# A change to a kernel

A Trainium2 kernel in raw Bass. Each change is traced through the code before it is run; then its result is given, and at the end why.

## The kernel

This version passes the check below.

~~~python
import concourse.bass as bass
from concourse import mybir
from contextlib import ExitStack
BATCH, FEATURES, D = 2048, 27, 128
SMALL_VOCAB = 1000
ONEHOT_TABLES = 11
HALF, TILE = 256, 128
HALVES = BATCH // HALF
FIRST, LAST = 0, HALVES - 1
PAD = 32
GROUP = 4
J = HALF // GROUP
PG = FEATURES - 1
PAIRS = FEATURES * PG // 2
CHUNK_AT = (0, 120, 231, 351)
CHUNKS = tuple(b - a for a, b in zip(CHUNK_AT, CHUNK_AT[1:]))
CHUNK = max(CHUNKS)
H1, H2 = 512, 256
HIGH, LOW = 0, 1
def is_half(i, h):
    return isinstance(i, int) and i == h
def slots(vocabs):
    onehot = [f for f in range(FEATURES) if vocabs[f] == SMALL_VOCAB][:ONEHOT_TABLES]
    gathered = [f for f in range(FEATURES) if f not in onehot]
    return gathered, onehot
def pair_rows(order):
    rows = []
    for f in range(1, FEATURES):
        for g in range(f):
            a, b = max(order[f], order[g]), min(order[f], order[g])
            rows.append(D + a * (a - 1) // 2 + b)
    return rows
def pair_reads():
    reads = []
    for n in range(PG):
        at = n * (n + 1) // 2
        c = [at < edge for edge in CHUNK_AT[1:]].index(True)
        cuts = (0, 16, n + 1) if n + 1 in (17, 19, 23) else (0, n + 1)
        for a, b in zip(cuts, cuts[1:]):
            reads.append((n, c, at - CHUNK_AT[c] + a, a, b))
    return reads
def dlrm_tower(nc, bottom, ids, ids_onehot, tables, w_bottom_a, w_pairs, w_bottom_b, b1, w2, b2, w3, scratch, out):
    fp32, fp32r, i32 = mybir.dt.float32, mybir.dt.float32r, mybir.dt.int32
    ALU = mybir.AluOpType
    ACT = mybir.ActivationFunctionType
    gathered, onehot = slots([t.shape[0] for t in tables])
    NG, NO = len(gathered), len(onehot)
    VB = 8
    VP = SMALL_VOCAB // VB
    VP_A = VP // 16 * 16
    FQ = 4
    TQ = (NG + FQ - 1) // FQ
    RAWS = 5
    units = [tuple(range(q, min(q + 2, NO))) for q in range(0, NO, 2)]
    VS = 2
    parts = [(n, v0) for n in range(len(units)) for v0 in range(0, VB, VS)]
    ID_SLOTS = 3
    HOT_SLOTS = 4
    assert len(units) == 6 and len(parts) % HOT_SLOTS == 0 and TQ == 4 and VP <= 128
    plan = ([("hot", 0), ("hot", 1), ("tile", 0, 0), ("hot", 2), ("tile", 0, 1), ("hot", 3), ("tile", 0, 2), ("hot", 4),
             ("tile", 0, 3), ("hot", 5)] + [("tile", 1, u) for u in range(TQ)])
    BUILDS = len(plan)
    BUILD_BANKS, GRAM_BANKS = 2, 4
    banks = [use[1] % BUILD_BANKS if use[0] == "hot" else
             BUILD_BANKS + use[2] % GRAM_BANKS if use[1] == 0 else (use[2] + len(units)) % BUILD_BANKS for use in plan]
    def bank_slots(u):
        return range(u * FQ, min((u + 1) * FQ, NG))
    def nth(*use):
        return plan.index(use)
    HOTS = len(parts)
    HOTS_INSIDE = HOTS - len(units)
    def parts_of(n):
        return [a for a in range(HOTS) if parts[a][0] == n]
    def ends_unit(a):
        return a == parts_of(parts[a][0])[-1]
    def inside_before(a):
        return len([b for b in range(a) if not ends_unit(b)])
    EARLY = 2
    JT = TILE // GROUP
    DUO = GROUP // 2
    STRIP = DUO * PAD
    GB = JT // 4
    GRAMS = 4
    GM = STRIP + DUO * FEATURES - 1
    EB = JT // 2
    GR = (GROUP - 1) * PAD + PG
    RB = 4
    RG = (PG + RB - 1) // RB
    M1, M2 = H1 // 128, H2 // 128
    reads = pair_reads()
    SOME_READS = 8
    CHUNK_READS = [len([r for r in reads if r[1] == c]) for c in range(3)]
    DENSE = M1 + M2 + 1
    TAIL = RG + 3
    def use_1(i, m):
        return (TAIL if is_half(i, LAST) else 0) + m
    def use_2(i, m):
        return use_1(i, M1 + m)
    def use_y(i):
        return use_1(i, M1 + M2)
    ctx = ExitStack()
    with ctx:
        def sb(name, shape, dt):
            return ctx.enter_context(nc.sbuf_tensor(name, shape, dt))
        def sem(name):
            return ctx.enter_context(nc.semaphore(name))
        KIB = 1024
        arena_at = (nc.sbuf_base + 31) // 32 * 32
        arena = sb("arena", [128, 20 * KIB // 4], fp32)
        weight_arena_at = (nc.sbuf_base + 31) // 32 * 32
        weight_arena = sb("weight_arena", [128, 14 * KIB // 4], fp32)
        def in_arena(name, shape, dt, at):
            return nc.alloc_sbuf_tensor_at(name, shape, dt, offset=arena_at + at)
        def in_weight_arena(name, shape, dt, at):
            return nc.alloc_sbuf_tensor_at(name, shape, dt, offset=weight_arena_at + at)
        raw = in_arena("raw", [128, RAWS, VB * D], fp32, 0)
        gram = in_arena("gram", [GM, 2, DUO, PG, JT], fp32, 0)
        gram_end = in_arena("gram_end", [GR, PG, J], fp32, 0)
        packed = in_arena("packed", [J, GROUP, PAIRS], fp32, 13 * KIB // 2)
        pairX = in_arena("pairX", [CHUNK, 3, HALF], fp32, 13 * KIB)
        h2 = in_arena("h2", [128, M2, HALF], fp32, 16 * KIB)
        y = in_arena("y", [1, HALF], fp32, 18 * KIB)
        w1p_raw = in_weight_arena("w1p_raw", [CHUNK, 3, H1], fp32, 0)
        w1b_raw = in_weight_arena("w1b_raw", [128, H1], fp32, 6 * KIB)
        w1b_more = in_weight_arena("w1b_more", [128, H1], fp32, 12 * KIB)
        pairT = in_weight_arena("pairT", [CHUNK, 2, 3, HALF], fp32r, 0)
        h1 = in_weight_arena("h1", [128, M1, HALF], fp32, 6 * KIB)
        embT = sb("embT", [128, HALF, FEATURES], fp32)
        rows = sb("rows", [128, 2, NG * D], fp32)
        idx = sb("idx", [128, BATCH // TILE, FEATURES], i32)
        table = sb("table", [128, NO, 2, VB * D], fp32r)
        id_raw = sb("id_raw", [128, ID_SLOTS, 2, HALF], i32)
        hot = sb("hot", [128, HOT_SLOTS, VS, 2, HALF], fp32r)
        vocab_i = sb("vocab_i", [128, VB], i32)
        vocab = sb("vocab", [128, VB], fp32)
        ident = sb("ident", [128, 128], fp32)
        bot = sb("bot", [128, HALF], fp32)
        botT = sb("botT", [128, 2, HALF], fp32r)
        w1p = sb("w1p", [CHUNK, 2, 3, H1], fp32r)
        w1b = sb("w1b", [128, 2, H1], fp32r)
        w2s = sb("w2s", [128, M1, H2], fp32)
        w3s = sb("w3s", [128, M2], fp32)
        b1s = sb("b1s", [128, M1], fp32)
        b2s = sb("b2s", [128, M2], fp32)
        ps_build = [ctx.enter_context(nc.psum_tensor(f"ps_build{i}", [128, 512], fp32)) for i in range(BUILD_BANKS)]
        ps_gram = [ctx.enter_context(nc.psum_tensor(f"ps_gram{i}", [128, 1024], fp32)) for i in range(2)]
        ps_dense = [ctx.enter_context(nc.psum_tensor(f"ps_dense{i}", [128, 512], fp32)) for i in range(2)]
        consts_made = sem("consts_made")
        weights_in = sem("weights_in")
        idx_in = [sem(f"idx_in{s}") for s in range(2)]
        rows_in = [[sem(f"rows_in{t}_{u}") for u in range(TQ)] for t in range(2)]
        raw_in = [sem(f"raw_in{s}") for s in range(RAWS)]
        id_in = [sem(f"id_in{s}") for s in range(ID_SLOTS)]
        bot_in = sem("bot_in")
        gram_out = sem("gram_out")
        pairs_in = [sem(f"pairs_in{c}") for c in range(3)]
        table_high = sem("table_high")
        table_low = sem("table_low")
        w1b_added = sem("w1b_added")
        weights_high = sem("weights_high")
        weights_low = sem("weights_low")
        loads_begun = sem("loads_begun")
        gathers_begun = sem("gathers_begun")
        hot_made = sem("hot_made")
        hot_used = sem("hot_used")
        built = sem("built")
        emb_done = sem("emb_done")
        grammed = [sem(f"grammed{b}") for b in range(2)]
        gram_dve = sem("gram_dve")
        gram_act = sem("gram_act")
        densed = sem("densed")
        bot_high = sem("bot_high")
        bot_low = sem("bot_low")
        pair_high = sem("pair_high")
        pair_low = sem("pair_low")
        h1_made = sem("h1_made")
        dense_act = sem("dense_act")
        pack_dve = sem("pack_dve")
        pack_act = sem("pack_act")
        dve_step = sem("dve_step")
        id_shifted = sem("id_shifted")
        out_done = sem("out_done")
        WEIGHT_LOADS = 7
        TILE_OUT = 16 * GROUP
        def gram_piece(t, b):
            src = gram_banks[b][0:GM, 0:GB * DUO * PG].rearrange("p (g c) -> p c g", g=GB)
            return gram[:, t].rearrange("p k n j -> p (k n) j")[:, :, b * GB:(b + 1) * GB], src
        def end_piece(t, b):
            src = gram_banks[2 * t + b][0:GR, 0:EB * PG].rearrange("p (g n) -> p n g", n=PG)
            return gram_end[:, :, t * JT + b * EB:t * JT + (b + 1) * EB], src
        gram_banks = [b[:, h * 512:(h + 1) * 512] for b in ps_gram for h in (0, 1)]
        all_banks = ps_dense + gram_banks + ps_build
        def build_at(s):
            return (ps_build + gram_banks)[banks[s]]
        def dense_at(i, w):
            ring = all_banks if is_half(i, LAST) else ps_dense
            return ring[w % len(ring)]
        def pack_pieces(u):
            for n in range(u * RB, min((u + 1) * RB, PG)):
                f = n + 1
                at = f * (f - 1) // 2
                src = dense_at(LAST, u)[0:J, (n % RB) * 128:(n % RB + 1) * 128]
                yield packed[0:J, :, at:at + f], src.rearrange("p (k g) -> p k g", k=GROUP)[:, :, 0:f]
        block = ctx.enter_context(nc.Block())
        @block.sync
        def _(sp):
            def load_idx(s, t0, t1):
                src = ids.rearrange("(t p) f -> p t f", p=TILE)
                sp.dma_start(idx[:, t0:t1, :], src[:, t0:t1, :]).then_inc(idx_in[s], 16)
            def load_ids(at, n):
                unit = units[n]
                src = ids_onehot[unit[0]:unit[-1] + 1, bass.ds(at, HALF)]
                s = n % ID_SLOTS
                sp.dma_start(id_raw[:, s, 0:len(unit), :],
                             src.unsqueeze(0).broadcast_to([128, len(unit), HALF])).then_inc(id_in[s], 16)
            def load_bottom(at):
                sp.dma_start(bot[:, :], bottom[:, bass.ds(at, HALF)]).then_inc(bot_in, 16)
            def load_table(q):
                src = tables[onehot[q]].rearrange("(p v) d -> p (v d)", v=VB)
                sp.dma_start(raw[0:VP_A, q % RAWS, :], src[0:VP_A, :]).then_inc(raw_in[q % RAWS], 16)
                sp.dma_start(raw[VP_A:VP, q % RAWS, :], src[VP_A:VP, :]).then_inc(raw_in[q % RAWS], 16)
            def store(i, at):
                sp.wait_ge(dense_act, (M2 + 1) * (i + 1))
                sp.sem_inc(loads_begun, 1)
                sp.dma_start(out[bass.ds(at, HALF), :].rearrange("b o -> o b"), y[:, :]).then_inc(out_done, 16)
            def next_ids(i, m, at, n):
                sp.wait_ge(hot_made, HOTS * i + parts_of(m)[-1] + 1)
                sp.sem_inc(loads_begun, 1)
                load_ids(at, n)
            def next_bottom(i, at):
                sp.wait_ge(bot_low, i)
                sp.sem_inc(loads_begun, 1)
                load_bottom(at)
            def write_gram(i, t):
                sp.wait_ge(gram_dve, GRAMS * i + 2 * (t + 1))
                sp.wait_ge(gram_act, GRAMS * i + 2 * (t + 1))
                sp.sem_inc(loads_begun, 1)
                for k in range(GROUP):
                    row = k // DUO * STRIP + k % DUO * FEATURES
                    src = gram[row:row + PG, t, k % DUO, :, :].rearrange("p n j -> p (n j)")
                    sp.dma_start(scratch[t * GROUP + k, :, :, :].rearrange("r n j -> r (n j)"), src).then_inc(gram_out, 16)
            def read_pairs(i, some):
                if 0 in some:
                    sp.wait_ge(gram_out, TILE_OUT * 2 * (i + 1))
                    sp.sem_inc(loads_begun, 1)
                src = scratch.rearrange("g r n j -> r g n j")
                for s in some:
                    n, c, p, a, b = reads[s]
                    sp.dma_start(pairX[p:p + b - a, c, :].rearrange("p (g j) -> p g j", j=JT),
                                 src[a:b, :, n, :]).then_inc(pairs_in[c], 16)
            def half(i, at, more=True):
                next_ids(i, 0, at, 3)
                write_gram(i - 1, 1)
                next_ids(i, 1, at, 4)
                read_pairs(i - 1, range(SOME_READS))
                next_ids(i, 2, at, 5)
                read_pairs(i - 1, range(SOME_READS, len(reads)))
                if more:
                    next_ids(i, 3, at + HALF, 0)
                next_bottom(i, at)
                if more:
                    next_ids(i, 4, at + HALF, 1)
                    next_ids(i, 5, at + HALF, 2)
                    write_gram(i, 0)
                store(i - 1, at - HALF)
            load_idx(0, 0, 1)
            load_ids(0, 0)
            load_table(0)
            load_ids(0, 1)
            load_table(1)
            load_table(2)
            load_ids(0, 2)
            load_table(3)
            load_idx(1, 1, BATCH // TILE)
            load_table(4)
            for q in range(RAWS, NO):
                sp.wait_ge(table_low, q - RAWS + 1)
                sp.sem_inc(loads_begun, 1)
                load_table(q)
                if q == 6:
                    next_ids(0, 0, 0, 3)
                if q == 8:
                    next_ids(0, 1, 0, 4)
                if q == 9:
                    next_ids(0, 2, 0, 5)
            load_bottom(0)
            next_ids(0, 3, HALF, 0)
            next_ids(0, 4, HALF, 1)
            next_ids(0, 5, HALF, 2)
            write_gram(0, 0)
            half(1, HALF)
            with sp.Fori(2, LAST) as i:
                half(i, sp.snap(i * HALF))
            half(LAST, LAST * HALF, False)
            store(LAST, LAST * HALF)
            sp.wait_ge(out_done, 16 * HALVES)
        @block.gpsimd
        def _(pool):
            nc.gpsimd.iota(vocab_i[:, :], pattern=[[1, VB]], base=0, channel_multiplier=VB).then_inc(consts_made, 1)
            nc.gpsimd.memset(ident[:, :], 0.0).then_inc(consts_made, 1)
            pool.wait_ge(consts_made, 2)
            nc.gpsimd.affine_select(out=ident[:, :], in_=ident[:, :], compare_op=ALU.not_equal, fill=1.0, base=0,
                                    pattern=[[-1, 128]], channel_multiplier=1).then_inc(consts_made, 1)
            def gather(i, t):
                for u in range(TQ):
                    if i > 0:
                        pool.wait_ge(built, BUILDS * (i - 1) + nth("tile", t, u) + 1)
                    pool.sem_inc(gathers_begun, 1)
                    for s in bank_slots(u):
                        f = gathered[s]
                        nc.gpsimd.indirect_dma_start(
                            rows[:, t, s * D:(s + 1) * D], None, tables[f],
                            bass.IndirectOffsetOnAxis(idx[:, 2 * i + t, f:f + 1], 0)).then_inc(rows_in[t][u], 16)
            pool.wait_ge(idx_in[0], 16)
            gather(0, 0)
            pool.wait_ge(idx_in[1], 16)
            gather(0, 1)
            for i in range(1, HALVES):
                for t in range(2):
                    gather(i, t)
        @block.vector
        def _(dve):
            def low_part(dst, whole, high):
                return nc.vector.tensor_tensor(dst, whole, high.bitcast(fp32), ALU.subtract)
            def split_table(q):
                dve.wait_ge(table_high, q + 1)
                low_part(table[0:VP, q, LOW, :], raw[0:VP, q % RAWS, :], table[0:VP, q, HIGH, :]).then_inc(table_low, 1)
            def make_hot(i, a):
                n, v0 = parts[a]
                w = len(units[n])
                shifted = id_raw[0:VP, n % ID_SLOTS, 0:w, :].bitcast(fp32)
                if v0 == 0:
                    s = n % ID_SLOTS
                    per_half = len(range(s, len(units), ID_SLOTS))
                    dve.wait_ge(id_in[s], 16 * (per_half * i + n // ID_SLOTS + 1))
                    nc.vector.tensor_scalar(shifted, id_raw[0:VP, n % ID_SLOTS, 0:w, :], vocab[0:VP, 0:1], None,
                                            ALU.subtract).then_inc(id_shifted, 1)
                    dve.wait_ge(id_shifted, len(units) * i + n + 1)
                if a >= HOT_SLOTS or not is_half(i, FIRST):
                    h, used = (i, a - HOT_SLOTS) if a >= HOT_SLOTS else (i - 1, a - HOT_SLOTS + HOTS)
                    if ends_unit(used):
                        dve.wait_ge(built, BUILDS * h + nth("hot", parts[used][0]) + 1)
                    else:
                        dve.wait_ge(hot_used, HOTS_INSIDE * h + inside_before(used) + 1)
                for v in range(VS):
                    last = nc.vector.tensor_scalar(hot[0:VP, a % HOT_SLOTS, v, 0:w, :], shifted, float(v0 + v), None,
                                                   ALU.is_equal)
                last.then_inc(hot_made, 1)
            def empty_gram(i, t):
                if t == 0 and not is_half(i, FIRST):
                    dve.wait_ge(gram_out, TILE_OUT * 2 * i)
                if is_half(i, LAST):
                    dve.wait_ge(grammed[0], GRAMS * LAST + t + 1)
                    nc.vector.tensor_copy(*end_piece(t, 0)).then_inc(gram_dve, 1)
                else:
                    for n in range(2):
                        dve.wait_ge(grammed[0], GRAMS * i + 2 * t + n + 1)
                        nc.vector.tensor_copy(*gram_piece(t, 2 * n + 0)).then_inc(gram_dve, 1)
            def bottom_low(i):
                dve.wait_ge(bot_high, i + 1)
                low_part(botT[:, LOW, :], bot[:, :], botT[:, HIGH, :]).then_inc(bot_low, 1)
            def pairs_low(i, c):
                n = CHUNKS[c]
                dve.wait_ge(pair_high, 3 * i + c + 1)
                whole = dense_at(i, RG + c)[0:n, 0:HALF] if is_half(i, LAST) else pairX[0:n, c, :]
                low_part(pairT[0:n, LOW, c, :], whole, pairT[0:n, HIGH, c, :]).then_inc(pair_low, 1)
            def add_w1b():
                dve.wait_ge(weights_in, 16 * WEIGHT_LOADS)
                nc.vector.tensor_tensor(w1b_raw[:, :], w1b_raw[:, :], w1b_more[:, :], ALU.add).then_inc(w1b_added, 1)
            def split_weights():
                dve.wait_ge(weights_high, 1)
                low_part(w1p[:, LOW, :, :], w1p_raw[:, :, :], w1p[:, HIGH, :, :]).then_inc(weights_low, 1)
                dve.wait_ge(weights_high, 2)
                low_part(w1b[:, LOW, :], w1b_raw[:, :], w1b[:, HIGH, :]).then_inc(weights_low, 1)
            def half(i, more=True):
                for a in range(HOT_SLOTS, HOTS):
                    make_hot(i, a)
                    if a == HOT_SLOTS + 1:
                        bottom_low(i - 1)
                    if is_half(i, FIRST + 1) and a == HOTS - 4:
                        add_w1b()
                if is_half(i, FIRST + 1):
                    split_weights()
                for c in range(3):
                    pairs_low(i - 1, c)
                grams(i, more)
            def grams(i, more=True):
                for t in range(2):
                    empty_gram(i, t)
                    for a in ((0, 1), (2, 3))[t] if more else ():
                        make_hot(i + 1, a)
            dve.wait_ge(consts_made, 1)
            nc.vector.tensor_copy(vocab[:, :], vocab_i[:, :]).then_inc(dve_step, 1)
            dve.wait_ge(dve_step, 1)
            for n, unit in enumerate(units):
                for a in parts_of(n):
                    make_hot(FIRST, a)
                for q in unit:
                    split_table(q)
            grams(FIRST)
            half(1)
            with dve.Fori(2, LAST) as i:
                half(i)
            half(LAST, False)
            bottom_low(LAST)
            for u in range(0, RG, 2):
                dve.wait_ge(densed, DENSE * LAST + u + 1)
                for dst, src in pack_pieces(u):
                    last = nc.vector.tensor_copy(dst, src)
                last.then_inc(pack_dve, 1)
            for c in range(3):
                pairs_low(LAST, c)
        @block.scalar
        def _(act):
            def load_weights():
                for dst, src in ((w1b_raw[:, :], w_bottom_a), (w1b_more[:, :], w_bottom_b),
                                 (w1p_raw[:, :, :], w_pairs.rearrange("(c p) h -> p c h", c=3)),
                                 (w2s[:, :, :], w2.rearrange("(c p) h -> p c h", p=128)),
                                 (w3s[:, :], w3), (b1s[:, :], b1), (b2s[:, :], b2)):
                    act.dma_start(dst, src).then_inc(weights_in, 16)
            def split_table(q):
                act.wait_ge(raw_in[q % RAWS], 32 * (q // RAWS + 1))
                nc.scalar.copy(table[0:VP, q, HIGH, :], raw[0:VP, q % RAWS, :]).then_inc(table_high, 1)
            def split_weights(n):
                if n == 1:
                    act.wait_ge(weights_in, 16 * WEIGHT_LOADS)
                    nc.scalar.copy(w1p[:, HIGH, :, :], w1p_raw[:, :, :]).then_inc(weights_high, 1)
                if n == 3:
                    act.wait_ge(w1b_added, 1)
                    nc.scalar.copy(w1b[:, HIGH, :], w1b_raw[:, :]).then_inc(weights_high, 1)
                if n == 4:
                    act.wait_ge(weights_low, 2)
            def emb_hot(i, p):
                s = nth("hot", p)
                act.wait_ge(built, BUILDS * i + s + 1)
                n = len(units[p])
                src = build_at(s)[:, 0:n * HALF].rearrange("p (q b) -> p b q", q=n)
                f = NG + units[p][0]
                nc.scalar.copy(embT[:, :, f:f + n], src).then_inc(emb_done, 1)
            def emb_tile(i, t, u):
                s = nth("tile", t, u)
                n = len(bank_slots(u))
                act.wait_ge(built, BUILDS * i + s + 1)
                src = build_at(s)[:, 0:n * 128].rearrange("p (f b) -> p b f", f=n)
                nc.scalar.copy(embT[:, t * TILE:(t + 1) * TILE, u * FQ:u * FQ + n], src).then_inc(emb_done, 1)
            def empty_gram(i, t):
                if t == 0 and not is_half(i, FIRST):
                    act.wait_ge(gram_out, TILE_OUT * 2 * i)
                if is_half(i, LAST):
                    act.wait_ge(grammed[1], GRAMS * LAST + t + 1)
                    nc.scalar.copy(*end_piece(t, 1)).then_inc(gram_act, 1)
                else:
                    for n in range(2):
                        act.wait_ge(grammed[1], GRAMS * i + 2 * t + n + 1)
                        nc.scalar.copy(*gram_piece(t, 2 * n + 1)).then_inc(gram_act, 1)
            def bottom_high(i):
                act.wait_ge(bot_in, 16 * (i + 1))
                nc.scalar.copy(botT[:, HIGH, :], bot[:, :]).then_inc(bot_high, 1)
            def pairs_high(i, c):
                n = CHUNKS[c]
                if is_half(i, LAST):
                    act.wait_ge(densed, DENSE * i + RG + c + 1)
                    whole = dense_at(i, RG + c)[0:n, 0:HALF]
                else:
                    act.wait_ge(pairs_in[c], 16 * CHUNK_READS[c] * (i + 1))
                    whole = pairX[0:n, c, :]
                nc.scalar.copy(pairT[0:n, HIGH, c, :], whole).then_inc(pair_high, 1)
            def layer1(i, m):
                w = use_1(i, m)
                act.wait_ge(densed, DENSE * i + w + 1)
                bank = dense_at(i, w)[:, 0:HALF]
                nc.scalar.activation(h1[:, m, :], bank, ACT.Relu, bias=b1s[:, m:m + 1]).then_inc(h1_made, 1)
            def layer2(i, m):
                w = use_2(i, m)
                act.wait_ge(densed, DENSE * i + w + 1)
                nc.scalar.activation(h2[:, m, :], dense_at(i, w)[:, 0:HALF], ACT.Relu,
                                     bias=b2s[:, m:m + 1]).then_inc(dense_act, 1)
            def layer3(i):
                w = use_y(i)
                act.wait_ge(densed, DENSE * i + w + 1)
                if not is_half(i, FIRST):
                    act.wait_ge(out_done, 16 * i)
                bank = dense_at(i, w)[0:1, 0:HALF]
                if is_half(i, LAST):
                    nc.scalar.copy(y[:, :].rearrange("p (j k) -> p k j", k=GROUP),
                                   bank.rearrange("p (k j) -> p k j", k=GROUP)).then_inc(dense_act, 1)
                else:
                    nc.scalar.copy(y[:, :].rearrange("p (t j k) -> p t k j", t=2, k=GROUP),
                                   bank.rearrange("p (t k j) -> p t k j", t=2, k=GROUP)).then_inc(dense_act, 1)
            def features(i, dense=None):
                for use in plan[0:BUILDS - TQ + EARLY]:
                    if use[0] == "hot":
                        emb_hot(i, use[1])
                        if is_half(i, FIRST + 1):
                            split_weights(use[1])
                    else:
                        emb_tile(i, use[1], use[2])
                    if use == ("hot", 0) and dense is not None:
                        bottom_high(dense)
            def first_tile(i, dense=None):
                if dense is not None:
                    for c in range(3):
                        pairs_high(dense, c)
                empty_gram(i, 0)
            def second_rows(i, dense=None):
                if dense is not None:
                    layer1(dense, 0)
                    layer1(dense, 1)
                emb_tile(i, 1, 2)
                if dense is not None:
                    layer1(dense, 2)
                    layer1(dense, 3)
                    layer2(dense, 0)
                    layer2(dense, 1)
                emb_tile(i, 1, 3)
                if dense is not None:
                    layer3(dense)
            def half(i, dense):
                features(i, dense)
                first_tile(i, dense)
                second_rows(i, dense)
                empty_gram(i, 1)
            for q in range(4):
                split_table(q)
            emb_hot(FIRST, 0)
            split_table(4)
            split_table(5)
            emb_hot(FIRST, 1)
            emb_tile(FIRST, 0, 0)
            split_table(6)
            split_table(7)
            emb_hot(FIRST, 2)
            emb_tile(FIRST, 0, 1)
            split_table(8)
            split_table(9)
            load_weights()
            emb_hot(FIRST, 3)
            emb_tile(FIRST, 0, 2)
            split_table(10)
            emb_hot(FIRST, 4)
            emb_tile(FIRST, 0, 3)
            emb_hot(FIRST, 5)
            for u in range(EARLY):
                emb_tile(FIRST, 1, u)
            first_tile(FIRST)
            second_rows(FIRST)
            empty_gram(FIRST, 1)
            half(1, 0)
            with act.Fori(2, LAST) as i:
                half(i, i - 1)
            half(LAST, LAST - 1)
            bottom_high(LAST)
            for u in range(1, RG, 2):
                act.wait_ge(densed, DENSE * LAST + u + 1)
                for dst, src in pack_pieces(u):
                    last = nc.scalar.copy(dst, src)
                last.then_inc(pack_act, 1)
            for c in range(3):
                pairs_high(LAST, c)
            for m in range(M1):
                layer1(LAST, m)
            for m in range(M2):
                layer2(LAST, m)
            layer3(LAST)
        @block.tensor
        def _(pe):
            def build_bank(i, s):
                same = [n for n in range(BUILDS) if banks[n] == banks[s]]
                if s > same[0]:
                    pe.wait_ge(emb_done, BUILDS * i + same[same.index(s) - 1] + 1)
                elif not is_half(i, FIRST):
                    pe.wait_ge(emb_done, BUILDS * (i - 1) + same[-1] + 1)
                    if banks[s] >= BUILD_BANKS:
                        pe.wait_ge(gram_dve, GRAMS * i)
                        pe.wait_ge(gram_act, GRAMS * i)
                return build_at(s)
            def dense_bank(i, w):
                if is_half(i, LAST):
                    freed = w - len(all_banks)
                    if w == 0:
                        pe.wait_ge(dense_act, (M2 + 1) * i)
                    if 0 <= freed < RG:
                        pe.wait_ge(pack_act if freed % 2 else pack_dve, freed // 2 + 1)
                    elif RG <= freed < TAIL:
                        pe.wait_ge(pair_low, 3 * i + freed - RG + 1)
                elif w < 2:
                    if not is_half(i, FIRST):
                        pe.wait_ge(dense_act, (M2 + 1) * i - w)
                elif w < 2 + M1:
                    pe.wait_ge(h1_made, M1 * i + w - 1)
                else:
                    pe.wait_ge(dense_act, (M2 + 1) * i + 1)
                return dense_at(i, w)
            def onehot_unit(i, n):
                s = nth("hot", n)
                bank = build_bank(i, s)
                for a in parts_of(n):
                    v0 = parts[a][1]
                    if is_half(i, FIRST) and v0 == 0:
                        pe.wait_ge(table_low, units[n][-1] + 1)
                    pe.wait_ge(hot_made, HOTS * i + a + 1)
                    for q in range(len(units[n])):
                        for v in range(VS):
                            row = (v0 + v) * D
                            for bits in (HIGH, LOW):
                                last = nc.tensor.matmul(bank[:, q * HALF:(q + 1) * HALF],
                                                        table[0:VP, units[n][q], bits, row:row + D],
                                                        hot[0:VP, a % HOT_SLOTS, v, q, :],
                                                        start=(v0 == v == q == bits == 0),
                                                        stop=(v0 == VB - VS and v == VS - 1 and bits == LOW),
                                                        skip_group_check=True)
                    last.then_inc(built if ends_unit(a) else hot_used, 1)
            def transpose_tile(i, t, u):
                pe.wait_ge(rows_in[t][u], 16 * len(bank_slots(u)) * (i + 1))
                bank = build_bank(i, nth("tile", t, u))
                for f, s in enumerate(bank_slots(u)):
                    last = nc.tensor.transpose(bank[:, f * 128:(f + 1) * 128], rows[:, t, s * D:(s + 1) * D], ident[:, :])
                last.then_inc(built, 1)
            def pair_products(i, t):
                pe.wait_ge(emb_done, BUILDS * i + (BUILDS if t else BUILDS - TQ))
                for b in range(4):
                    if t == 1 and b % 2 == 0:
                        pe.wait_ge(gram_dve, GRAMS * i + b // 2 + 1)
                    if t == 1 and b % 2 == 1:
                        pe.wait_ge(gram_act, GRAMS * i + b // 2 + 1)
                    for g in range(GB):
                        for q in range(2):
                            at = t * TILE + (b * GB + g) * GROUP + q * DUO
                            x = embT[:, at:at + DUO, :]
                            last = nc.tensor.matmul(
                                gram_banks[b][STRIP * q:STRIP * q + GM - STRIP, g * DUO * PG:(g + 1) * DUO * PG],
                                x.rearrange("p k g -> p (k g)")[:, 0:GM - STRIP], x[:, :, 1:FEATURES],
                                start=True, stop=True, tile_position=(0, STRIP * q))
                    last.then_inc(grammed[b % 2], 1)
            def end_products(t):
                pe.wait_ge(emb_done, BUILDS * LAST + (BUILDS if t else BUILDS - TQ))
                for b in range(2):
                    for g in range(EB):
                        for k in range(GROUP):
                            x = embT[:, t * TILE + (b * EB + g) * GROUP + k, :]
                            last = nc.tensor.matmul(gram_banks[2 * t + b][PAD * k:PAD * k + PG, g * PG:(g + 1) * PG],
                                                    x[:, 0:PG], x[:, 1:FEATURES], start=True, stop=True,
                                                    tile_position=(0, PAD * k))
                    last.then_inc(grammed[b], 1)
            def split_product(bank, w, x, first=False, end=False):
                for m, (a, b) in enumerate(((HIGH, HIGH), (HIGH, LOW), (LOW, HIGH))):
                    last = nc.tensor.matmul(bank, w(a), x(b), start=(first and m == 0), stop=(end and m == 2))
                return last
            def layer1_bottom(i, m):
                if m == 0:
                    pe.wait_ge(bot_low, i + 1)
                if m == 0 and is_half(i, FIRST):
                    pe.wait_ge(weights_low, 2)
                split_product(dense_bank(i, use_1(i, m))[:, 0:HALF], lambda a: w1b[:, a, m * 128:(m + 1) * 128],
                              lambda b: botT[:, b, :], first=True)
            def layer1_pairs(i, m):
                for c in range(3):
                    n = CHUNKS[c]
                    if m == 0:
                        pe.wait_ge(pair_low, 3 * i + c + 1)
                    last = split_product(dense_at(i, use_1(i, m))[:, 0:HALF],
                                         lambda a: w1p[0:n, a, c, m * 128:(m + 1) * 128],
                                         lambda b: pairT[0:n, b, c, :], end=(c == 2))
                last.then_inc(densed, 1)
            def layer2(i, m, chunks=range(M1)):
                w = use_2(i, m)
                bank = dense_bank(i, w) if 0 in chunks else dense_at(i, w)
                cols = slice(m * 128, (m + 1) * 128)
                for c in chunks:
                    if m == 0:
                        pe.wait_ge(h1_made, M1 * i + c + 1)
                    last = nc.tensor.matmul(bank[:, 0:HALF], w2s[:, c, cols], h1[:, c, :], start=(c == 0), stop=(c == M1 - 1))
                if M1 - 1 in chunks:
                    last.then_inc(densed, 1)
            def layer3(i):
                bank = dense_bank(i, use_y(i))
                for c in range(M2):
                    pe.wait_ge(dense_act, (M2 + 1) * i + c + 1)
                    last = nc.tensor.matmul(bank[0:1, 0:HALF], w3s[:, c:c + 1], h2[:, c, :],
                                            start=(c == 0), stop=(c == M2 - 1))
                last.then_inc(densed, 1)
            def relayout():
                pe.wait_ge(gram_dve, GRAMS * LAST + 2)
                pe.wait_ge(gram_act, GRAMS * LAST + 2)
                for u in range(RG):
                    bank = dense_bank(LAST, u)
                    for n in range(u * RB, min((u + 1) * RB, PG)):
                        last = nc.tensor.transpose(bank[0:J, (n % RB) * 128:(n % RB) * 128 + GR], gram_end[0:GR, n, :],
                                                   ident[0:GR, 0:GR])
                    last.then_inc(densed, 1)
            def pairs_back():
                pe.wait_ge(pack_dve, (RG + 1) // 2)
                pe.wait_ge(pack_act, RG // 2)
                for c in range(3):
                    bank = dense_bank(LAST, RG + c)
                    for k in range(GROUP):
                        last = nc.tensor.transpose(bank[0:CHUNKS[c], k * J:(k + 1) * J],
                                                   packed[0:J, k, CHUNK_AT[c]:CHUNK_AT[c + 1]], ident[0:J, 0:J])
                    last.then_inc(densed, 1)
            def features(i):
                for use in plan[0:BUILDS - TQ + EARLY]:
                    if use[0] == "hot":
                        onehot_unit(i, use[1])
                    else:
                        transpose_tile(i, use[1], use[2])
            def first_tile(i):
                if is_half(i, LAST):
                    end_products(0)
                else:
                    pair_products(i, 0)
            def second_rows(i, dense=None):
                if dense is not None:
                    for m in (0, 1):
                        layer1_bottom(dense, m)
                        layer1_pairs(dense, m)
                transpose_tile(i, 1, 2)
                if dense is not None:
                    for m in (2, 3):
                        layer1_bottom(dense, m)
                        layer1_pairs(dense, m)
                    for m in range(M2):
                        layer2(dense, m)
                transpose_tile(i, 1, 3)
                if dense is not None:
                    layer3(dense)
            def second_tile(i):
                if is_half(i, LAST):
                    end_products(1)
                else:
                    pair_products(i, 1)
            def half(i, dense):
                features(i)
                first_tile(i)
                second_rows(i, dense)
                second_tile(i)
            pe.wait_ge(consts_made, 3)
            features(FIRST)
            first_tile(FIRST)
            second_rows(FIRST)
            second_tile(FIRST)
            half(1, 0)
            with pe.Fori(2, LAST) as i:
                half(i, i - 1)
            half(LAST, LAST - 1)
            relayout()
            pairs_back()
            for m in range(M1):
                layer1_bottom(LAST, m)
            for m in range(M1):
                layer1_pairs(LAST, m)
            for chunks in (range(M1 - 1), [M1 - 1]):
                for m in range(M2):
                    layer2(LAST, m, chunks)
            layer3(LAST)
def kernel(**inputs):
    import numpy as _np
    import concourse.bacc as _bacc
    from concourse import mybir as _mybir
    from concourse.bass_utils import run_bass_kernel_spmd as _run
    nc = _bacc.Bacc("TRN2", target_bir_lowering=False, num_devices=1, dynamic_dma_scratch_size=4096)
    tables = [_np.asarray(inputs[f"tbl_{f}"]) for f in range(FEATURES)]
    ids = _np.asarray(inputs["ids"])
    w1 = _np.asarray(inputs["W_top1"])
    gathered, onehot = slots([t.shape[0] for t in tables])
    bottom = _np.asarray(inputs["r_bottom_mlp_out"])
    by_tile = bottom.reshape(2 * HALVES, TILE // GROUP, GROUP, D).transpose(3, 0, 2, 1).reshape(D, BATCH)
    by_half = bottom.reshape(HALVES, J, GROUP, D).transpose(3, 0, 2, 1).reshape(D, BATCH)
    w_pairs = _np.zeros((3, CHUNK, H1), w1.dtype)
    for c in range(3):
        w_pairs[c, 0:CHUNKS[c]] = w1[pair_rows(gathered + onehot)[CHUNK_AT[c]:CHUNK_AT[c + 1]]]
    layouts = {
        "bottom": _np.concatenate([by_tile[:, 0:LAST * HALF], by_half[:, LAST * HALF:]], axis=1),
        "ids": ids,
        "ids_onehot": ids[:, onehot].T,
        "w_bottom_a": w1[0:D],
        "w_pairs": w_pairs.reshape(3 * CHUNK, H1),
        "w_bottom_b": w1[D + PAIRS:],
        "b1": _np.asarray(inputs["b_top1"]).reshape(H1 // 128, 128).T,
        "w2": _np.asarray(inputs["W_top2"]),
        "b2": _np.asarray(inputs["b_top2"]).reshape(H2 // 128, 128).T,
        "w3": _np.asarray(inputs["W_top3"]).reshape(H2 // 128, 128).T,
    }
    arrays, args = {}, {}
    def operand(name, a):
        a = _np.ascontiguousarray(a)
        arrays[name + "_dram"] = a
        return nc.dram_tensor(name + "_dram", a.shape, _mybir.dt.from_np(a.dtype), kind="ExternalInput").ap()
    for name, a in layouts.items():
        args[name] = operand(name, a)
    args["tables"] = [operand(f"tbl_{f}", t) for f, t in enumerate(tables)]
    args["scratch"] = nc.dram_tensor("gram_dram", (2 * GROUP, PG, PG, TILE // GROUP), _mybir.dt.float32, kind="Internal").ap()
    args["out"] = nc.dram_tensor("y_dram", (BATCH, 1), _mybir.dt.float32, kind="ExternalOutput").ap()
    dlrm_tower(nc, **args)
    r = _run(nc, [arrays], core_ids=[0])
    return r.results[0]["y_dram"]
~~~

## The check

Each version is built for the chip and then run in the instruction-level simulator with its race detector on. The run must end, and the outputs must be finite and agree with the reference within bounds. A version can fail by a data race, a semaphore race, a deadlock, NaN or inf, wrong values, a read of memory that it has not written, or a refusal by the build. The simulator fills memory that was never written with NaN and refuses most reads of bytes that still belong to an earlier tile.

## Change 1, to the kernel above

~~~diff
--- before.py
+++ after.py
@@ -3,7 +3,7 @@
 from contextlib import ExitStack
 BATCH, FEATURES, D = 2048, 27, 128
 SMALL_VOCAB = 1000
-ONEHOT_TABLES = 11
+ONEHOT_TABLES = 12
 HALF, TILE = 256, 128
 HALVES = BATCH // HALF
 FIRST, LAST = 0, HALVES - 1
@@ -537,6 +537,7 @@
             emb_hot(FIRST, 3)
             emb_tile(FIRST, 0, 2)
             split_table(10)
+            split_table(11)
             emb_hot(FIRST, 4)
             emb_tile(FIRST, 0, 3)
             emb_hot(FIRST, 5)
@@ -734,6 +735,8 @@
                 second_rows(i, dense)
                 second_tile(i)
             pe.wait_ge(consts_made, 3)
+            short = TQ - 1
+            nc.tensor.transpose(build_at(nth("tile", 0, short))[:, len(bank_slots(short)) * 128:512], ident[:, :], ident[:, :])
             features(FIRST)
             first_tile(FIRST)
             second_rows(FIRST)
~~~

### Trace

1. The diff, hunk by hunk.
- `ONEHOT_TABLES = 12` alters `slots`, `NG`, `NO`, `units[5]`, `table`, `rows`, `ids_onehot` and the number of raw loads.
- `split_table(11)` on ACT touches `raw` slot 1, `raw_in[1]` and `table_high`.
- The PE prologue gains a transpose of `ident` into columns `len(bank_slots(3))*128:512` of the bank of `("tile",0,3)`.

2. Shapes. With twelve 1000-row tables, `NO`=12 and `NG`=15. The input list is not printed; with only eleven, `split_table(11)` would index past `table`. The `[:ONEHOT_TABLES]` cap suggests more exist, but this stays a residual risk. `TQ=(15+3)//4`=4, there are six units and 24 parts, so the assert holds. `bank_slots(3)` is 12..14.

3. Space in bytes per partition: arenas 20480+14336=34816; `embT` 27648 gives 62464; `rows` 15360 gives 77824; `idx` 1728 gives 79552; `table` 98304 gives 177856; `id_raw` 6144 gives 184000; `hot` 16384 gives 200384; both vocabs 64, `ident` 512, `bot` 1024 and `botT` 2048 give 204032; `w1p` 12288 gives 216320; `w1b` and `w2s` 8192 give 224512; three small tensors padded to 32 give 224608. The Trainium skill gives 224 KiB active, 229376. Less `dynamic_dma_scratch_size=4096` leaves 225280, so 672 bytes remain for the base. The base value is not printed; it fits if the base is small.

4. Raw loads. Does table 11 overwrite a live slot? Slot 11%5=1 last held table 6. Sync waits `table_low >= 11-5+1`=7, which is DVE's read of table 6; that read itself waited for `table_high >= 7`, so ACT's read is over too. ACT's new wait is `32*(11//5+1)`=96 on `raw_in[1]`: tables 1, 6, 11 give three times 32. The count is exact.

5. Could the new ACT wait close a cycle? ACT waits at `split_table(11)` for a load that needs DVE's `split_table(6)`. DVE reaches it after unit 3's hot parts, which need `built` for unit 2 and ids loaded at q=6. ACT has already done tables 6 and 7, and emptied hot 0 to 3. Sync at q=9 waits `hot_made >= 12`, made before unit 3. Nothing there depends on table 11. DVE then builds unit 5's hot parts, which need PE's unit 4; that needs `table_low >= 10` and bank 0 free from hot 2, both earlier. DVE then splits 10 and 11, and PE's unit 5 waits `units[5][-1]+1`=12. There is no cycle.

6. Does `gram` overlay `raw` slot 1 too early? `gram` covers 13 KiB of the arena. DVE reads table 11 before its `empty_gram`; PE waited `table_low >= 12` before unit 5, before any `grammed` increment. ACT's write waits on `grammed[1]`, so it follows DVE's last raw read.

7. Unit 5 now has width 2. `load_ids` brings rows 10:12, `hot` gets `w`=2, and the product fills 512 columns. Only the first matmul has `start`, with q=1 finding clear bits and overwriting, as the Trainium skill's PSUM page describes for later groups on disjoint columns. `emb_hot` writes features 15+10=25 to 27, exactly the end of `embT`. `pair_rows(gathered + onehot)` permutes the weights by the same order.

8. Gathers. Bank 3 has three gathers per tile, and PE waits `16*3*(i+1)`; `rows_in` receives 48 per half. `rows` has 15*128 columns, and slot 14 ends at 1920. Reuse still waits on `built` for the tile. The counts close.

9. What becomes of the fourth transpose's columns? `banks` for `("tile",0,3)` is 2+3=5, hence `gram_banks[3]`. `gram_piece` reads 117 rows by 8*2*26=416 columns, but the matmuls write rows 0..52 and 64..116. Rows 53..63 rely on earlier transposes, which now reach only column 384. Columns 384..415 would be NaN there, were it not for the new transpose writing 384:512 on all 128 partitions.

10. Is the new transpose sound? Its source is ready, since `consts_made, 3` precedes it. Output is 128 by 128 fp32 inside one bank. It has no increment, but ACT reads that bank after `grammed[1]` reaches 2, set by a later PE matmul; the Trainium skill states that matmuls complete in program order. Later `start` flags clear bits, not data, so the bytes remain finite.

11. The last half. `end_piece` reads rows 0..121, columns 0..415, with gaps such as rows 26..31 and 58..63. In bank 3, rows 58..63 at columns 384..415 hold the primed data; the rest hold transposes or gram products. `relayout` transposes these finite values, and `pack_pieces` drops the gap columns. The other gram banks still receive four full slots. Tile 1's short bank is in `ps_build`, where `emb_tile` reads only 384 columns.

12. Weighing: no counted semaphore, bank or alias fails. The riskiest new access is the read of `gram_banks[3]` rows 53..63, columns 384..415, closed by the priming transpose. The remaining risks are the 672-byte margin and the unseen table count. The forecast is a pass.

Verdict before the run: it passes the check (chance of passing: 87 in 100).

### Result

The version passed the check. It also gave the right result on a Trainium2 chip.

## Why change 1 passed

A near version read memory that it had not written, or went out of bounds:

~~~text
RuntimeError: Attempt to read data for psum tensor ps_gram1 (id: 4) accessed memory that's partially uninitialized
~~~

From that version to this one:

~~~diff
--- before.py
+++ after.py
@@ -736,4 +736,6 @@
                 second_tile(i)
             pe.wait_ge(consts_made, 3)
+            short = TQ - 1
+            nc.tensor.transpose(build_at(nth("tile", 0, short))[:, len(bank_slots(short)) * 128:512], ident[:, :], ident[:, :])
             features(FIRST)
             first_tile(FIRST)
~~~

The weak place is `gram_banks[3]`, the second half of `ps_gram1`, which holds `("tile", 0, 3)`. `gram_piece` reads 117 rows by 416 columns. `pair_products` writes only rows 0..52 and 64..116, so rows 53..63 are finite only if something wrote them earlier.

In the kernel before, `NG` was 16, so four transposes filled all 512 columns. With `NG` at 15, `bank_slots(3)` has three slots and the transposes stop at column 384. The added `nc.tensor.transpose(build_at(nth("tile", 0, short))[:, len(bank_slots(short)) * 128:512], ident[:, :], ident[:, :])` writes columns 384..511 on all 128 partitions. It runs after `pe.wait_ge(consts_made, 3)` and before any read of the bank. Later `start` flags clear bits, not data, as the Trainium skill's PSUM page says.

The near version lacks just that transpose and its `short` line, and stops with a partly uninitialized read of `ps_gram1`. The message names no instruction; the reader is likely ACT's `nc.scalar.copy(*gram_piece(t, 2 * n + 1))` with `t` = 0 and `n` = 1. The deciding rule, that every PSUM byte read must have been written, comes from the checker's message.

The trace in hindsight. The forecast was right. Step 9 decided it: it found rows 53..63, columns 384..415, and named the transpose that fills them; the near version's message names the same tensor. Step 11 carried this correctly to `end_piece`, where rows 58..63 still rely on the primed data.

Recounted: 224608 bytes with 672 left, `raw_in[1]` at 96, 24 parts, bank index 5 and the 416 columns.

Step 2 rested on the unprinted list of table sizes, and step 3 on the unprinted SBUF base. The pass settles both: a twelfth 1000-row table exists, since `split_table(11)` would otherwise index past `table`, and the allocation fits.

To carry over. When a change shortens the set of transposes that fill a PSUM bank, compare the rectangle later copied out of that bank with what the remaining transposes and matmuls write, including rows in gaps between row strips. If a one-time write covers the gap, check that it precedes the first read and that its data survives until the last one.
